# A change to a kernel

A Trainium2 kernel in raw Bass. Each change is traced through the code before it is run; then its result is given, and at the end why.

## The inputs

The reference program's inputs, by name, type and shape:

~~~text
x: float32 [16, 256, 256]
cond_1024: float32 [16, 256]
ctx_1024: float32 [16, 77, 256]
L0_xcond_ln_gamma: float32 [256]
L0_xcond_ln_beta: float32 [256]
L0_xcond_Wq: float32 [256, 256]
L0_xcond_Wk: float32 [256, 256]
L0_xcond_Wv: float32 [256, 256]
L0_xcond_router_W: float32 [768, 3]
L0_xcond_router_b: float32 [3]
L0_xcond_e_w1: float32 [3, 768, 512]
L0_xcond_e_b1: float32 [3, 512]
L0_xcond_e_w2: float32 [3, 512, 256]
L0_xcond_e_b2: float32 [3, 256]
L0_xcond_gate_w1: float32 [768, 256]
L0_xcond_gate_b1: float32 [256]
L0_xcond_gate_w2: float32 [256, 256]
L0_xcond_gate_b2: float32 [256]
L0_xcond_out_w: float32 [256, 256]
L0_xcond_out_b: float32 [256]
L1_xcond_W_mod: float32 [256, 1536]
L1_xcond_b_mod: float32 [1536]
L1_xcond_W_qkv: float32 [256, 768]
L1_xcond_b_qkv: float32 [768]
L1_xcond_W_proj: float32 [256, 256]
L1_xcond_b_proj: float32 [256]
L1_xcond_W_qc: float32 [256, 256]
L1_xcond_b_qc: float32 [256]
L1_xcond_W_kvc: float32 [256, 512]
L1_xcond_b_kvc: float32 [512]
L1_xcond_W_cproj: float32 [256, 256]
L1_xcond_b_cproj: float32 [256]
L1_xcond_W_mlp1: float32 [256, 1024]
L1_xcond_b_mlp1: float32 [1024]
L1_xcond_W_mlp2: float32 [1024, 256]
L1_xcond_b_mlp2: float32 [256]
L2_xcond_adaln_w: float32 [256, 1536]
L2_xcond_adaln_b: float32 [1536]
L2_xcond_qkv_w: float32 [256, 768]
L2_xcond_qkv_b: float32 [768]
L2_xcond_sa_proj_w: float32 [256, 256]
L2_xcond_sa_proj_b: float32 [256]
L2_xcond_q_w: float32 [256, 256]
L2_xcond_q_b: float32 [256]
L2_xcond_kv_w: float32 [256, 512]
L2_xcond_kv_b: float32 [512]
L2_xcond_ca_proj_w: float32 [256, 256]
L2_xcond_ca_proj_b: float32 [256]
L2_xcond_fc1_w: float32 [256, 1024]
L2_xcond_fc1_b: float32 [1024]
L2_xcond_fc2_w: float32 [1024, 256]
L2_xcond_fc2_b: float32 [256]
L3_xcond_ln1_g: float32 [256]
L3_xcond_ln1_b: float32 [256]
L3_xcond_aff1_w: float32 [256, 512]
L3_xcond_aff1_b: float32 [512]
L3_xcond_ln2_g: float32 [256]
L3_xcond_ln2_b: float32 [256]
L3_xcond_aff2_w: float32 [256, 512]
L3_xcond_aff2_b: float32 [512]
L3_xcond_sa_qw: float32 [256, 256]
L3_xcond_sa_qb: float32 [256]
L3_xcond_sa_kw: float32 [256, 256]
L3_xcond_sa_kb: float32 [256]
L3_xcond_sa_vw: float32 [256, 256]
L3_xcond_sa_vb: float32 [256]
L3_xcond_sa_ow: float32 [256, 256]
L3_xcond_sa_ob: float32 [256]
L3_xcond_ca_qw: float32 [256, 256]
L3_xcond_ca_qb: float32 [256]
L3_xcond_ca_kw: float32 [256, 256]
L3_xcond_ca_kb: float32 [256]
L3_xcond_ca_vw: float32 [256, 256]
L3_xcond_ca_vb: float32 [256]
L3_xcond_ca_ow: float32 [256, 256]
L3_xcond_ca_ob: float32 [256]
L3_xcond_ffn_w1: float32 [256, 1024]
L3_xcond_ffn_b1: float32 [1024]
L3_xcond_ffn_w2: float32 [1024, 256]
L3_xcond_ffn_b2: float32 [256]
~~~

## The kernel

This version passes the check below. Parts that the changes do not touch are left out, as marked.

~~~python
import numpy as np
NB, NT, D, NC_TOK = 16, 256, 256, 77
NH, HD = 16, 16
P = 128
TT, CC = NT // P, D // P
MLP = 1024
MC = MLP // P
NE, RH = 3, 512
# ... lines 9 to 15 stand in the diff
             "L3_xcond_sa_ow", "L3_xcond_ca_ow")
FEATURE_COLUMNS = {
    "L1_xcond_W_qkv": ((0, 2 * D),), "L1_xcond_b_qkv": ((0, 2 * D),),
    "L1_xcond_W_qc": ((0, D),), "L1_xcond_b_qc": ((0, D),),
    "L1_xcond_W_kvc": ((0, D),), "L1_xcond_b_kvc": ((0, D),),
    "L2_xcond_qkv_w": ((0, 2 * D),), "L2_xcond_qkv_b": ((0, 2 * D),),
    "L2_xcond_q_w": ((0, D),), "L2_xcond_q_b": ((0, D),),
    "L2_xcond_kv_w": ((0, D),), "L2_xcond_kv_b": ((0, D),),
    "L3_xcond_sa_qw": ((0, D),), "L3_xcond_sa_qb": ((0, D),), "L3_xcond_sa_kw": ((0, D),), "L3_xcond_sa_kb": ((0, D),),
    "L3_xcond_ca_qw": ((0, D),), "L3_xcond_ca_qb": ((0, D),), "L3_xcond_ca_kw": ((0, D),), "L3_xcond_ca_kb": ((0, D),),
}
TURNED = ("L0_xcond_Wq", "L0_xcond_Wk")
NU = 3 * NB
class Signal:
    def __init__(self, sem, per=1, step=1):
        self.sem, self.per, self.step = sem, per, step
    def at(self, u, k=None):
# ... lines 33 to 40 left out
class Bank:
    def __init__(self, ap):
        self.ap, self.semaphore, self.value = ap, None, 0
    def next_turn(self, signal, u, k=None):
        before = self.semaphore, self.value
        self.semaphore, self.value = signal.at(u, k)
        return before
def build(nc, t):
# ... lines 49 to 56 left out
    def scratch(name, shape):
        return nc.dram_tensor(name, shape, F32, kind="Internal").ap()
    xs = [scratch(f"x_after_L{i}", (NB, NT, D)) for i in range(3)] + [t["out"]]
    rows = [scratch("rows_L0", (NB, NE))] + [scratch(f"rows_L{i}", (NB, 4 * D)) for i in (1, 2, 3)]
# ... lines 61 to 68 left out
    with root, nc.allow_non_contiguous_dma(reason="bias vectors as columns, a few KB"):
# ... lines 70 to 72 left out
        eps5 = sbr("eps5", [P, 2])
        eps6 = sbr("eps6", [P, 2])
        condT = sbr("condT", [P, CC, NB])
        cond_siluT = sbr("cond_siluT", [P, CC, NB])
        bcols = [None] + [sbr(f"b_col{i}", [P, 16]) for i in (1, 2, 3)]
        tabs = [None] + [sbr(f"tab{i}", [P, NB, 8]) for i in (1, 2, 3)]
        def layer_buffers(stack, i):
            sb = buffers(stack)
            return dict(
                bv=sb(f"b_v{i}", [P, D]), boc=sb(f"b_oc{i}", [P, D]))
        W = dict(o=sbr("w_o", [P, CC, D]), oc=sbr("w_oc", [P, CC, D]))
        split = [None] + [scratch(f"split_L{i}", (12, P, 2 * CC * D)) for i in (1, 2, 3)]
# ... lines 85 to 91 stand in the diff
        s_w = [nc.alloc_semaphore(f"weights_L{L}") for L in range(4)]
        def layer_parts(L):
            if L == 1:
                g = lambda k: t["L1_xcond_" + k]
                return dict(qkv=[g("W_qkv")], o=g("W_proj"), qc=g("W_qc"), kvc=[g("W_kvc")], oc=g("W_cproj"),
                            w1=g("W_mlp1"), w2=g("W_mlp2"), bqkv=g("b_qkv"), bqc=g("b_qc"), bkvc=g("b_kvc"),
                            boc=g("b_cproj"), b1=g("b_mlp1"))
            if L == 2:
                g = lambda k: t["L2_xcond_" + k]
                return dict(qkv=[g("qkv_w")], o=g("sa_proj_w"), qc=g("q_w"), kvc=[g("kv_w")], oc=g("ca_proj_w"),
                            w1=g("fc1_w"), w2=g("fc2_w"), bqkv=g("qkv_b"), bqc=g("q_b"), bkvc=g("kv_b"),
                            boc=g("ca_proj_b"), b1=g("fc1_b"))
# ... lines 104 to 132 left out
        with nc.cleanup_on_exit(), ExitStack() as for_mixture:
# ... lines 134 to 137 left out
            mixture(nc, t, mix, layer_loads(1), s_w[1],
                    [own_load(1, k) for k in ("o", "oc")], pieces(1) + pieces(2) + pieces(3), split,
                    column_loads(1) + column_loads(2) + column_loads(3), cross_weights(1), kc_rows, vc_rows, ctT_rows,
                    column, xs[0], s_last, rows, consts, chunks, spread, by_tile, buffers)
        WT[0] = layer_buffers(root, 0)
        blocks(nc, t, xs, tabs, bcols, rows, ident, half, eps5, eps6, WT, s_w, n_w, layer_loads,
               W, W_in, split, own_load, kc_rows, vc_rows, ctT_rows, kl_rows, [cross_weights(L) for L in (2, 3)],
               chunks, column, spread, s_last, by_tile, buffers)
def mixture_buffers(nc, t, chunks, column, spread, buffers, stack):
# ... lines 147 to 158 left out
    for i, b in enumerate((t["L1_xcond_b_mod"], t["L2_xcond_adaln_b"])):
# ... lines 160 to 164 left out
    mix.update(x=[sb(f"m_x{i}", [P, TT, D]) for i in range(2)], xn=sb("m_xn", [P, TT, D]), nx=sb("m_nx", [P, CC, NT]),
               st=sb("m_st", [P, TT, 6]), mv=sb("m_mv", [P, TT, 2]), rstd=sb("m_rstd", [P, TT]),
               ctx=sb("m_ctx", [NC_TOK, D]), ctxT=sb("m_ctxT", [P, CC, NC_TOK]), kqT=sb("m_kqT", [P, CC, NC_TOK]),
               v=sb("m_v", [NC_TOK, D]), mx=sb("m_mx", [P, TT]), sm=sb("m_sm", [P, TT]), rs=sb("m_rs", [P, TT]),
               wgt=sb("m_wgt", [P, TT, NC_TOK]), wgtT=sb("m_wgtT", [NC_TOK, NT]), ar=sb("m_ar", [P, NB, NE]),
               lg=sb("m_lg", [P, TT, NE]), rmx=sb("m_rmx", [P, TT]), rsm=sb("m_rsm", [P, TT]),
               rex=sb("m_rex", [P, TT, NE]), evT=sb("m_evT", [P, CC, NT]),
               comb0=sb("m_comb0", [P, 2, 4, NT], F32R))
    S = signals(nc, "m",
                plain=dict(
                    xt=1, ctxt=1, kv=1, sc=1, wt=1, ev=1, lgp=1, hp=6, ep=NE, g1p=1, g2p=1, tm=1,
                    ctxT=1, vS=1, exp=1, wgtT=1, evT=1, evhi=1, nxhi=1, rexp=1, hs=6, g1s=1, th=1,
                    st=TT, mv=1, xn=1, nx=1, mx=2, rs=1, wn=1, lg=1, rmx=1, rrs=1, prob=1, hh=6, r=4 * NE,
                    gp=1, rg=1, tab=4,
# ... lines 179 to 185 stand in the diff
def prepare(nc, t, mix, rows, consts, chunks, column, spread, by_tile, buffers):
    from concourse import mybir
    from contextlib import ExitStack
    F32 = mybir.dt.float32
    ALU, ACT, AX = mybir.AluOpType, mybir.ActivationFunctionType, mybir.AxisListType
    S = mix["signals"]
    x, xn, nx, st, mv, rstd, ctx, ctxT, kqT, v = (mix[k] for k in (
        "x", "xn", "nx", "st", "mv", "rstd", "ctx", "ctxT", "kqT", "v"))
    mx, sm, rs, wgt, wgtT, ar, lg, rmx, rsm, rex, evT, comb = (mix[k] for k in (
        "mx", "sm", "rs", "wgt", "wgtT", "ar", "lg", "rmx", "rsm", "rex", "evT", "comb0"))
    ident, half, eps5, eps6, condT, cond_siluT, tabs = consts
    g = lambda k: t["L0_xcond_" + k]
    with ExitStack() as stack:
# ... lines 199 to 210 left out
        sem = nc.alloc_semaphore
# ... lines 212 to 236 left out
        def _(e):
# ... lines 238 to 242 left out
            for dst, src in mix["first"]:
                e.dma_start(dst, src).then_inc(s_first, 16)
            for dst, src in anchors:
                e.dma_start(dst, src).then_inc(s_anchor, 16)
            e.dma_start(w_router[:, :, :], chunks(g("router_W")[2 * D:3 * D, :])).then_inc(s_router, 16)
            for dst, src in later:
                e.dma_start(dst, src).then_inc(s_banchor, 16)
            e.dma_start(g1[:, :, :], chunks(g("gate_w1")[0:2 * D, :])).then_inc(s_g1, 16)
            for dst, src in mix["loads"]:
                e.dma_start(dst, src).then_inc(mix["ready"], 16)
# ... lines 253 to 532 left out
def mixture(nc, t, mix, loads_L1, s_w1, own_L1, raw_pieces, split, columns, cross, kc_rows, vc_rows, ctT_rows, column, x_out, s_last, rows, consts, chunks, spread, by_tile, buffers):
# ... lines 534 to 541 left out
    with ExitStack() as stack:
# ... lines 543 to 559 left out
        kv_k, kv_v = sb("m_kvk", [P, 2, CC, P], F32R), sb("m_kvv", [P, NH, VW])
        banks = [Bank(stack.enter_context(nc.psum_tensor(f"m_ps{i}", [P, 2, 256], F32))) for i in range(8)]
        fb, hb, eb, gb = banks[0:2], banks[2:5], banks[5:7], banks[7]
        groups = [(i + 1, j, w[:, j * D:(j + 1) * D])
                  for i, w in enumerate((t["L1_xcond_W_mod"], t["L2_xcond_adaln_w"])) for j in range(6)]
# ... lines 565 to 568 left out
        gates = [i for i, (layer, j, _) in enumerate(groups) if (layer, j) in row_biases]
        S = mix["signals"]
# ... lines 571 to 576 left out
        kv_stored = S["kts"]
# ... lines 578 to 585 left out
        def _(e):
# ... lines 587 to 632 left out
            def store(g):
                if live(g):
                    e.wait_ge(*S["y"].at(g))
                    e.dma_start(by_tile(x_out[g, :, :]), x[g % 3][:, :, :]).then_inc(S["store"].sem if g < NB - 1 else s_last, 16)
# ... lines 637 to 640 left out
                    e.dma_start(kv_w[:, :, j * n:(j + 1) * n], chunks(w[j])).then_inc(S["kw"].sem, 16)
                e.dma_start(kv_bk[:, :], column(bk)).then_inc(S["kw"].sem, 16)
                e.dma_start(kv_bv[:, :], spread(bv)).then_inc(S["kw"].sem, 16)
            def load_tile(w):
                if not live_tile(w):
                    return
                if w:
                    e.wait_ge(*S["ktt"].at(w - 1))
                n = tokens_of(w)
                e.dma_start(kv_x[0:n, :], context_rows[P * w:P * w + n, :]).then_inc(S["ktx"].sem, 16)
            def store_keys_values(w):
                if not live_tile(w):
# ... lines 653 to 662 stand in the diff
                if not live_tile(w):
                    return
                e.wait_ge(*S["ktT"].at(w))
                e.dma_start(ctT_rows[w, :, :], kv_xT[:, 0, :]).then_inc(S["ktc"].sem, 16)
            for n in range(2, N_ITER):
                p, f, g = n, n - 1, n - 2
                if n == 2:
                    load_group(1)
                    load_cross_weights()
                load_x(p)
                load_group(p)
                load_context(p)
# ... lines 675 to 677 left out
                if 2 <= n < 7:
                    for dst, src in loads_L1[n - 2::5]:
                        e.dma_start(dst, src).then_inc(s_w1, 16)
                if n >= 8:
                    for dst, src in columns[n - 8::N_ITER - 8]:
                        e.dma_start(dst, src).then_inc(S["col"].sem, 16)
                if n == 7:
                    for dst, src, signal in own_L1:
                        e.dma_start(dst, src).then_inc(signal.sem, 16)
# ... lines 687 to 694 left out
            e.wait_ge(*kv_stored.at(N_TILES - 1))
# ... lines 696 to 699 left out
        def _(e):
# ... lines 701 to 751 left out
            e.memset(kv_v[:, :, HD:HD + 1], 1.0).then_inc(S["ktone"].sem, 1)
# ... lines 753 to 769 left out
        def _(e):
# ... lines 771 to 875 left out
            def tile_keys_high(w):
# ... lines 877 to 880 left out
                if w:
                    e.wait_ge(*kv_stored.at(w - 1))
                else:
                    e.wait_ge(*S["kw"].at(0))
                for m in range(CC):
                    ac = e.activation(kv_k[:, 0, m, 0:n], gb.ap[:, 0, m * P:m * P + n], ACT.Identity,
# ... lines 887 to 910 left out
        def _(e):
# ... lines 912 to 1077 left out
            def tile_values(w):
# ... lines 1079 to 1082 left out
                if w:
                    e.wait_ge(*kv_stored.at(w - 1))
# ... lines 1085 to 1087 left out
                e.tensor_tensor(kv_v[0:n, :, 0:HD], gb.ap[0:n, 1, :].rearrange("p (h d) -> p h d", d=HD),
                                kv_bv[0:n, :].rearrange("p (h d) -> p h d", d=HD), ALU.add).then_inc(S["ktv"].sem, 1)
            def tile_keys_low(w):
# ... lines 1091 to 1094 left out
                for m in range(CC):
                    lo = e.scalar_tensor_tensor(kv_k[:, 1, m, 0:n], gb.ap[:, 0, m * P:m * P + n], kv_bk[:, m:m + 1],
                                                kv_k[:, 0, m, 0:n].bitcast(F32), ALU.add, ALU.subtract)
# ... lines 1098 to 1125 left out
        def _(e):
            def turn(bank, signal, u, k=None):
                sem, value = bank.next_turn(signal, u, k)
# ... lines 1129 to 1259 left out
            def tile_turned(w):
# ... lines 1261 to 1265 left out
                for i, src in enumerate((kv_x, kv_xn)):
                    for k in range(CC):
                        mm = e.transpose(gb.ap[:, i, k * P:k * P + n], src[0:n, k * P:(k + 1) * P], ident[0:n, 0:n])
# ... lines 1269 to 1308 left out
def blocks(nc, t, xs, tabs, bcols, rows, ident, half, eps5, eps6, WT, s_w, n_w, layer_loads, W, W_in, split, own_load, kc_rows, vc_rows, ctT_rows, kl_rows,
           late_cross, chunks, column, spread, s_last, by_tile, buffers):
# ... lines 1311 to 1314 left out
    SCALE = HD ** -0.5
    TERMS = ((0, 0), (1, 0), (0, 1))
    PARTS = ((0, 3), (3, 6), (6, 8))
    with ExitStack() as stack:
# ... lines 1319 to 1332 left out
        q_cat = [sb(f"q_cat{i}", [P, NPAIR, NT], F32R) for i in range(2)]
        k_cat = [sb(f"k_cat{i}", [P, NPAIR, NT], F32R) for i in range(2)]
# ... lines 1335 to 1343 left out
        qc_cat = sb("qc_cat", [P, NPAIR, NT], F32R)
        kc_cat = [sb(f"kc_cat{i}", [P, NPAIR, CPAD], F32R) for i in range(2)]
# ... lines 1346 to 1360 left out
        score = [Bank(stack.enter_context(nc.psum_tensor(f"score{i}", [P, 2, 512], F32))) for i in range(2)]
# ... lines 1362 to 1368 left out
        s_one, s_ones, s_sel, s_none = (nc.alloc_semaphore(k) for k in ("b_zeros", "b_ones", "b_sel", "b_none"))
        S = signals(nc, "b",
                    plain=dict(
                        Q_xt=1, Q_qp=1, Q_kp=1, V_vp=1, A_sp=NPAIR, A_mt=1, A_stp=NPAIR, A_pv=4, A_rb=1, T_op=1,
                        K_xt=1, K_qp=1, K_sp=3, K_mt=1, B_stp=4, B_pv=4, B_rb=1, B_op=1,
                        C_xt=1, C_hp=4, C_down=4,
                        Q_xT=1, Q_qh=1, Q_kh=1, A_mh=1, A_ex=NPAIR, A_ue=2,
                        K_xT=1, K_qh=1, K_mh=1, B_ex=4, B_ue=2, C_xT=1, C_h=4, C_hh=4, C_hl=4,
                        P_st=2, P_mv=1, P_xn=1, Q_ql=1, Q_kl=1, V_vs=1, A_mx=NPAIR, A_ml=1,
                        A_rc=1, A_rh=1, A_rl=1, A_on=1, T_og=1, T_st=2, T_mv=1, T_xn=1,
                        K_ql=1, K_mx=3, K_ml=1, B_rc=1, B_rh=1, B_rl=1, B_on=1, B_xc=1,
                        C_st=2, C_mv=1, C_xn=1, C_y=1,
                        P_ve=1, P_rstd=1, A_res=1, T_xb=1, T_ve=1, T_rstd=1,
                        K_res=1, C_ve=1, C_rstd=1, C_res=1, C_yo=1,
# ... lines 1383 to 1391 stand in the diff
        def layer(u):
            return u // NB + 1
        LATE = 2 * N_TILES
        def late(u, j):
            return u * 20 + j
        def live_late(u, j):
            return u >= 0 and j < 20 and late(u, j) < LATE
        def tile_of(q):
            return q // 2, q % 2, min(P, NB * NC_TOK - P * (q // 2))
        def weights_of(u):
            return WT[layer(u) % 2]
        def eps_of(u):
            return eps5 if layer(u) == 3 else eps6
        def slot(phase, i):
            return p_f[(i if phase == "A" else NPAIR + i) % 6]
        def slot_used(phase, u, i):
            if phase == "A" and i >= 6:
                return S["A_pv"].at(u, (i - 6) // 2 + 1)
            if phase == "A" and i < 2:
                return S["A_pv"].at(u - 1, (i + 6) // 2 + 1) if u else None
            if phase == "A" and u >= 2:
                return S["B_pv"].at(u - 2, i - 1)
            if phase == "A":
                return S["A_pv"].at(0, i // 2 + 1) if u else None
            return S["A_pv"].at(u + 1, (i + 2) // 2 + 1) if u + 1 < NU else S["B_pv"].at(u - 1, i + 1)
        block = stack.enter_context(nc.Block())
# ... lines 1418 to 1427 stand in the diff
                    if order[i] == 0:
                        copy_rows(dst, width, src, 0, i, signal)
            def low_rows(u, dst, width, src, low, order, signal):
                e.wait_ge(*low.at(u))
                for i in range(3):
                    if order[i] == 1:
                        copy_rows(dst, width, src, 1, i, signal)
            def max_out(u, mT, part, dst, ready, row):
# ... lines 1436 to 1442 stand in the diff
                elif u == NB - 1:
                    e.wait_ge(s_last, 16)
                e.dma_start(dst[:, :, :], by_tile(xs[layer(u) - 1][u % NB, :, :])).then_inc(signal.sem, 16)
            def row_load(u, dst, i, signal):
                e.dma_start(dst[:, :], rows[layer(u)][u % NB, i * D:(i + 1) * D].unsqueeze(0).to_broadcast([P, D])
                            ).then_inc(signal.sem, 16)
            def sums_out(u, sums, buf, evac, rc, signal):
                if not live(u):
                    return
                e.wait_ge(*evac.at(u))
                if u:
                    e.wait_ge(*rc.at(u - 1))
                e.dma_start(sums[:, :], buf[16::32, :, :, :].rearrange("g t c n -> g (t c n)")
                            ).then_inc(signal.sem, 16)
            def pack(u, buf, sums, signal):
# ... lines 1458 to 1460 left out
                for g in range(4):
                    e.dma_start(buf[32 * g + HD:32 * g + 2 * HD, 0, :, :],
                                buf[32 * g:32 * g + HD, 1, :, :]).then_inc(signal.sem, 16)
            def recips_out(u, dst, src, rh, rl, rb, signal):
# ... lines 1465 to 1471 left out
                e.dma_start(dst[0:NH, :].bitcast(F32), src[:, 0, :].bitcast(F32)).then_inc(signal.sem, 16)
                e.wait_ge(*rl.at(u))
                e.dma_start(dst[NH:2 * NH, :].bitcast(F32), src[:, 1, :].bitcast(F32)).then_inc(signal.sem, 16)
            def load_x(p):
                if not live(p):
                    return
                if p:
                    e.wait_ge(*S["Q_xl"].at(p - 1))
                x_load(p, x_a, S["P_x"])
            def query_rows_high(q):
                if not live(q):
# ... lines 1483 to 1488 stand in the diff
                    low_rows(q, q_cat[q % 2], NT, q_hl, S["Q_ql"], (0, 1, 0), S["Q_qcat"])
            def key_rows_high(q):
                if not live(q):
                    return
                if q == 0:
                    e.wait_ge(s_ones, 2)
                if q >= 2:
                    e.wait_ge(*S["A_stp"].at(q - 2))
                high_rows(q, k_cat[q % 2], NT, k_hl, S["Q_kh"], (0, 0, 1), S["Q_kcat"])
            def key_rows_low(q):
                if live(q):
                    low_rows(q, k_cat[q % 2], NT, k_hl, S["Q_kl"], (0, 0, 1), S["Q_kcat"])
# ... lines 1501 to 1510 left out
                    return
                if a:
                    e.wait_ge(*S["T_og"].at(a - 1))
                row_load(a, gate_a, 0, S["A_gate"])
            def load_cross_keys(a):
                if not live(a):
                    return
                if a >= 2:
                    e.wait_ge(*S["B_stp"].at(a - 2))
                elif a == 0:
                    e.wait_ge(s_ones, 2)
# ... lines 1522 to 1531 stand in the diff
                if a >= 2:
                    e.wait_ge(*S["B_pv"].at(a - 2))
                if a % NB == 0 and layer(a) > 1:
                    e.wait_ge(*S[f"L_vs{layer(a) - 2}"].at(N_TILES - 1))
                at = a % NB * NC_TOK
                e.dma_start(vc_s[a % 2][:, :, :].rearrange("k h c -> k (h c)"),
                            vc_rows[layer(a) - 1, at:at + NC_TOK, :]).then_inc(S[f"K_vs{a % 2}"].sem, 16)
            def late_load(u, j):
                q = late(u, j)
                if not live_late(u, j) or q % 2:
                    return
                w = q // 2
                if w >= 2:
                    e.wait_ge(*S["L_p"].at(q - 3))
                e.dma_start(late_xT[w % 2], ctT_rows[w, :, :]).then_inc(S[f"L_x{w % 2}"].sem, 16)
            def late_store(u, j):
                if not live_late(u, j):
                    return
                q = late(u, j)
                w, i, n = tile_of(q)
                e.wait_ge(*S["L_lo"].at(q))
                e.dma_start(kl_rows[i, :, :, :, P * w:P * w + n].rearrange("p a c n -> p (a c) n"),
# ... lines 1554 to 1571 stand in the diff
                    low_rows(a, qc_cat, NT, qc_hl, S["K_ql"], (0, 1, 0), S["K_qcat"])
            def load_mlp_bias(c):
                if not live(c):
                    return
                if c:
                    e.wait_ge(*S["C_res"].at(c - 1))
                row_load(c, bias_c, 3, S["C_bias"])
            def load_mlp_gate(d):
                if not live(d):
                    return
                if d:
                    e.wait_ge(*S["C_y"].at(d - 1))
                row_load(d, gate_c, 2, S["C_gate"])
            def store(d):
# ... lines 1586 to 1588 left out
                e.dma_start(by_tile(xs[layer(d)][d % NB, :, :]), y_c[:, :, :]).then_inc(S["C_store"].sem, 16)
            def self_max_rows_out(a, part):
                max_out(a, mT_a, part, q_cat[a % 2], S["A_ml" if part else "A_mh"], S["A_mrow"])
            def cross_max_rows_out(a, part):
                max_out(a, mT_b, part, qc_cat, S["K_ml" if part else "K_mh"], S["K_mrow"])
            def self_sums_out(a):
                sums_out(a, s_a, u_a, S["A_ue"], S["A_rc"], S["A_sum"])
            def cross_sums_out(b):
                sums_out(b, s_b, u_b, S["B_ue"], S["B_rc"], S["B_sum"])
            def self_recips_out(a):
                recips_out(a, rcat_a, r_a, S["A_rh"], S["A_rl"], S["A_rb"], S["A_rec"])
            def cross_recips_out(b):
                recips_out(b, rcat_b, r_b, S["B_rh"], S["B_rl"], S["B_rb"], S["B_rec"])
            def self_pack(a):
                pack(a, u_a, S["A_sum"], S["A_pack"])
            def cross_pack(b):
                pack(b, u_b, S["B_sum"], S["B_pack"])
# ... lines 1606 to 1672 left out
            e.wait_ge(*S["C_store"].at(NU - 1))
        @block.gpsimd
        def _(e):
            def bias_added(out, x, bias, signal):
                e.tensor_tensor(out[:, :, :], x[:, :, :], bias.unsqueeze(1).to_broadcast([P, TT, D]),
                                ALU.add).then_inc(signal.sem, 1)
            def rstd_of(u, bufs, eps, n, tiles, mv_done, applied, ve, done):
                _, mv, rstd = bufs
                e.wait_ge(*mv_done.at(u))
                if u:
                    e.wait_ge(*applied.at(u - 1))
                e.tensor_tensor(rstd[0:n, 0:tiles], mv[0:n, 0:tiles, 1], eps[0:n, 0:tiles],
                                ALU.add).then_inc(ve.sem, 1)
# ... lines 1686 to 1691 stand in the diff
            e.memset(rcat_a[:, :].bitcast(F32), 0.0).then_inc(s_ones, 1)
            e.memset(rcat_b[:, :].bitcast(F32), 0.0).then_inc(s_none, 1)
            picked = p_f[0][0:64, 0:2 * P].rearrange("s (c b d) -> s c b d", c=CC, b=8)
            e.memset(p_f[0][:, 0:2 * P], 0.0).then_inc(s_sel, 1)
            for h in range(2):
                e.wait_ge(s_sel, h + 1)
                e.affine_select(out=picked, in_=picked, compare_op=ALU.not_equal, fill=1.0, base=-16 * h,
                                pattern=[[-1, CC], [-2, 8], [0, HD]], channel_multiplier=1).then_inc(s_sel, 1)
            def mlp_rstd(c):
                if live(c):
                    rstd_of(c, st_c, eps_of(c), P, TT, S["C_mv"], S["C_xn"], S["C_ve"], S["C_rstd"])
            def self_rstd(q):
# ... lines 1704 to 1751 left out
            for i in range(2):
                e.memset(late_v[i][:, :, HD:HD + 1], 1.0).then_inc(S["L_one"].sem, 1)
# ... lines 1754 to 1767 left out
        def _(e):
# ... lines 1769 to 1775 left out
            def high_part(u, view, dst, at, ready, out, done):
# ... lines 1777 to 1779 left out
                for m in range(CC):
                    ac = e.activation(dst[:, 0, m, 0:view(m).shape[1]], view(m), ACT.Identity,
# ... lines 1782 to 1808 left out
            def max_high(u, mT, bank, mt, out, done):
# ... lines 1810 to 1812 left out
                e.activation(mT[:, 0, :], bank.ap[0:NH, 0, :], ACT.Copy).then_inc(done.sem, 1)
# ... lines 1814 to 1825 left out
            def cross_max_high(b):
                if live(b):
                    max_high(b, mT_b, B_KMT, S["K_mt"], S["K_mrow"], S["K_mh"])
            def self_max_high(m):
                if live(m):
                    max_high(m, mT_a, B_MT, S["A_mt"], S["A_mrow"], S["A_mh"])
# ... lines 1832 to 1847 left out
            def queries_high(q):
                if live(q):
                    high_part(q, lambda i: B_QQ.ap[:, i, :], q_hl, 0, S["Q_qp"], S["Q_qcat"], S["Q_qh"])
            def keys_high(q):
                if live(q):
                    high_part(q, lambda i: B_QK.ap[:, i, :], k_hl, 2, S["Q_kp"], S["Q_kcat"], S["Q_kh"])
# ... lines 1854 to 1860 left out
            def cross_queries_high(a):
                if live(a):
                    high_part(a, lambda i: B_KQ.ap[:, i, :], qc_hl, 4, S["K_qp"], S["K_qcat"], S["K_qh"])
# ... lines 1864 to 1867 left out
            def load_own(L, k):
                dst, src, signal = own_load(L, k)
                e.dma_start(dst, src).then_inc(signal.sem, 16)
            def late_high(u, j):
# ... lines 1872 to 1878 left out
                else:
                    e.wait_ge(*S["L_w"].at(0))
# ... lines 1881 to 1892 left out
            def load_late_weights():
                for i, (w, bk, bv) in enumerate(late_cross):
                    for j in range(len(w)):
                        n = w[j].shape[1]
                        for k in range(CC):
                            e.dma_start(late_w[i][k][:, j * n:(j + 1) * n], w[j][P * k:P * (k + 1), :]
                                        ).then_inc(S["L_w"].sem, 16)
                    e.dma_start(late_bk[:, i, :], column(bk)).then_inc(S["L_w"].sem, 16)
                    e.dma_start(late_bv[i][:, :], spread(bv)).then_inc(S["L_w"].sem, 16)
# ... lines 1902 to 1935 left out
            def next_rest(n):
                if n == 6:
                    e.wait_ge(*S["L_lo"].at(LATE - 1))
                if 6 <= n < 15:
                    for dst, src in layer_loads(2)[n - 6::9]:
                        e.dma_start(dst, src).then_inc(s_w[2], 16)
# ... lines 1942 to 1944 left out
                if NB + 7 <= n < NB + 16:
                    for dst, src in layer_loads(3)[n - NB - 7::9]:
                        e.dma_start(dst, src).then_inc(s_w[3], 16)
# ... lines 1948 to 2045 left out
        def _(e):
# ... lines 2047 to 2066 left out
            def low_part(u, view, dst, at, high, out, done):
# ... lines 2068 to 2070 left out
                for m in range(CC):
                    n = view(m).shape[1]
                    lo = e.scalar_tensor_tensor(dst[:, 1, m, 0:n], view(m), bcols[layer(u)][:, at + m:at + m + 1],
                                                dst[:, 0, m, 0:n].bitcast(F32), ALU.add, ALU.subtract)
# ... lines 2075 to 2090 left out
            def self_max(u, i):
# ... lines 2092 to 2096 left out
                e.tensor_reduce(m_a[:, :, i::NPAIR].rearrange("p t h -> p h t"),
# ... lines 2098 to 2109 left out
            def max_low(u, mT, bank, high, out, done):
# ... lines 2111 to 2113 left out
                e.tensor_tensor(mT[:, 1, :], bank.ap[0:NH, 0, :], mT[:, 0, :].bitcast(F32),
# ... lines 2115 to 2164 left out
            def cross_max_low(b):
                if live(b):
                    max_low(b, mT_b, B_KMT, S["K_mh"], S["K_mrow"], S["K_ml"])
            def self_max_low(m):
                if live(m):
                    max_low(m, mT_a, B_MT, S["A_mh"], S["A_mrow"], S["A_ml"])
            def self_recips(a):
                if live(a):
                    recips(a, s_a, rc_a, r_a, S["A_sum"], S["A_rec"], S["A_rc"], S["A_rh"], S["A_rl"])
            def cross_recips(b):
                if live(b):
                    recips(b, s_b, rc_b, r_b, S["B_sum"], S["B_rec"], S["B_rc"], S["B_rh"], S["B_rl"])
            def self_heads_normed(a):
                if live(a):
                    heads_normed(a, oT_a, B_RA, u_a, S["A_rb"], S["A_pack"], S["T_op"], S["A_on"])
            def cross_heads_normed(b):
                if live(b):
                    if b == 0:
                        e.wait_ge(*S["L_ks1"].at(N_TILES - 1))
                    heads_normed(b, oT_b, B_RB, u_b, S["B_rb"], S["B_pack"], S["B_op"], S["B_on"])
            def queries_low(q):
                if live(q):
                    low_part(q, lambda i: B_QQ.ap[:, i, :], q_hl, 0, S["Q_qh"], S["Q_qcat"], S["Q_ql"])
            def keys_low(q):
                if live(q):
                    low_part(q, lambda i: B_QK.ap[:, i, :], k_hl, 2, S["Q_kh"], S["Q_kcat"], S["Q_kl"])
            def cross_queries_low(a):
                if live(a):
                    low_part(a, lambda i: B_KQ.ap[:, i, :], qc_hl, 4, S["K_qh"], S["K_qcat"], S["K_ql"])
            def values_out(m):
# ... lines 2195 to 2201 left out
                e.tensor_tensor(v_s[:, :, :, 0:HD], B_V.ap[:, :, :].rearrange("p t (h d) -> p t h d", d=HD),
                                weights_of(m)["bv"][:, :].rearrange("p (h d) -> p h d", d=HD).unsqueeze(1)
                                .to_broadcast([P, TT, NH, HD]), ALU.add).then_inc(S["V_vs"].sem, 1)
            def late_values(u, j):
# ... lines 2206 to 2212 left out
                else:
                    e.wait_ge(*S["L_w"].at(0))
                    e.wait_ge(*S["L_one"].at(0))
                e.tensor_tensor(late_v[i][0:n, :, 0:HD], B_L[q].ap[0:n, 1, :].rearrange("p (h d) -> p h d", d=HD),
                                late_bv[i][0:n, :].rearrange("p (h d) -> p h d", d=HD), ALU.add)
# ... lines 2218 to 2222 left out
            def mlp_gated(d):
# ... lines 2224 to 2227 left out
                if d:
                    e.wait_ge(*S["C_store"].at(d - 1))
# ... lines 2230 to 2236 left out
                e.tensor_tensor(x_b[:, :, :], B_T.ap[:, :, :], x_b[:, :, :], ALU.add).then_inc(S["T_xb"].sem, 1)
            def cross_sum(b):
                if not live(b):
                    return
                e.wait_ge(*S["B_op"].at(b))
                e.wait_ge(*S["K_res"].at(b))
                if b:
                    e.wait_ge(*S["C_res"].at(b - 1))
                else:
                    e.wait_ge(*S["L_p"].at(LATE - 1))
                    e.wait_ge(*S["L_vs0"].at(N_TILES - 1))
# ... lines 2248 to 2253 stand in the diff
            def selection_out():
                e.wait_ge(s_sel, 3)
                e.tensor_copy(sel[:, :, :].rearrange("s c m -> s (c m)"), p_f[0][:, 0:2 * P]).then_inc(s_sel, 1)
            for bank in heads_banks:
                e.memset(bank.ap[:, :, :], 0.0)
            selection_out()
            for n in range(0, 57):
                self_max(n - 5, 1)
                cross_max_low(n - 7)
                self_recips(n - 6)
                late_values(n - 6, 9)
# ... lines 2265 to 2320 left out
        def _(e):
            def turn(bank, signal, u, k=None):
                sem, value = bank.next_turn(signal, u, k)
                if value:
                    e.wait_ge(sem, value)
            def turned(bank, src, done):
                for tt in range(TT):
                    for i in range(CC):
                        mm = e.transpose(bank.ap[:, i, tt * P:(tt + 1) * P], src[:, tt, i * P:(i + 1) * P], ident[:, :])
                mm.then_inc(done.sem, 1)
            def late_keys_values(u, j):
# ... lines 2332 to 2335 left out
                if q == 0:
                    e.wait_ge(*S["L_w"].at(0))
# ... lines 2338 to 2381 left out
                for i in range(CC):
                    mm = e.matmul(bank.ap[:, i, :], sel[:, i, :], rcat[:, :], start=True, stop=True)
                mm.then_inc(done.sem, 1)
            def self_plain(m, i):
                if not live(m):
                    return
                bank, qm, km = score[i % 2], q_cat[m % 2], k_cat[m % 2]
                if i == 0:
                    e.wait_ge(*S["Q_qcat"].at(m))
                    e.wait_ge(*S["Q_kcat"].at(m))
                turn(bank, S["A_mx"], m, i + 1)
# ... lines 2393 to 2400 stand in the diff
                    return
                bank, qa, ka = score[i % 2], q_cat[a % 2], k_cat[a % 2]
                if i == 0:
                    e.wait_ge(*S["A_mrow"].at(a))
                turn(bank, S["A_ex"], a, i + 1)
# ... lines 2406 to 2413 stand in the diff
                    return
                bank = heads_banks[i // 2]
                e.wait_ge(*S["A_ex"].at(a, 2 * i + 2))
                if i == 0:
                    e.wait_ge(*S["V_vs"].at(a))
                if i % 2 == 0:
                    turn(bank, S["A_ue"], a, i // 2 + 1)
                for kc in range(TT):
                    for j in range(2):
                        for hf in range(2):
                            g, pf = 2 * hf + j, slot("A", 2 * i + j)
                            at = hf * 512 + kc * NT
                            mm = e.matmul(bank.ap[32 * g:32 * g + VW, i % 2, :], v_s[:, kc, 8 * j + 2 * i + hf, :],
                                          pf[:, at:at + NT], start=(kc == 0), stop=(kc == TT - 1))
                mm.then_inc(S["A_pv"].sem, 1)
            def cross_plain(b, i):
                if not live(b):
                    return
                bank, (lo, hi) = B_KP[i], PARTS[i]
                if i == 0:
                    e.wait_ge(*S["K_qcat"].at(b))
                    e.wait_ge(*S[f"K_kcat{b % 2}"].at(b // 2))
                turn(bank, S["K_mx"], b, i + 1)
                for m in range(lo, hi):
                    for tt in range(TT):
# ... lines 2439 to 2446 stand in the diff
                    return
                bank = score[i % 2]
                if i == 0:
                    e.wait_ge(*S["K_mrow"].at(b))
                turn(bank, S["B_ex"], b, i + 1)
# ... lines 2452 to 2459 stand in the diff
                    return
                bank = heads_banks[i // 2]
                e.wait_ge(*S["B_ex"].at(b, i + 1))
                if i == 0:
                    e.wait_ge(*S[f"K_vs{b % 2}"].at(b // 2))
                if i % 2 == 0:
                    turn(bank, S["B_ue"], b, i // 2 + 1)
                for j in range(2):
                    for hf in range(2):
                        g, at = 2 * hf + j, hf * 512 + j * NT
                        mm = e.matmul(bank.ap[32 * g:32 * g + VW, i % 2, :], vc_s[b % 2][:, 8 * j + 2 * i + hf, :],
# ... lines 2471 to 2517 left out
            def self_recips_spread(a):
                if live(a):
                    recips_spread(a, B_RA, rcat_a, S["A_rec"], S["A_on"], S["A_rb"])
            def cross_recips_spread(b):
                if live(b):
                    recips_spread(b, B_RB, rcat_b, S["B_rec"], S["B_on"], S["B_rb"])
# ... lines 2524 to 2661 left out
                self_turned(n - 1)
def kernel(**inputs):
    import concourse.bacc as bacc
    from concourse import mybir
    from concourse.bass_utils import run_bass_kernel_spmd
    nc = bacc.Bacc("TRN2", target_bir_lowering=False, num_devices=1, dynamic_dma_scratch_size=1024)
    arrays, t = {}, {}
    for name in inputs:
        a = np.ascontiguousarray(inputs[name])
        if name in TURNED:
            a = np.ascontiguousarray(a.T)
        if name == "L0_xcond_e_w2":
# ... lines 2674 to 2682 stand in the diff
        t[name] = nc.dram_tensor(f"in_{name}_dram", a.shape, mybir.dt.from_np(a.dtype), kind="ExternalInput").ap()
    t["out"] = nc.dram_tensor("out_0_dram", (NB, NT, D), mybir.dt.float32, kind="ExternalOutput").ap()
    build(nc, t)
    r = run_bass_kernel_spmd(nc, [arrays], core_ids=[0])
    return r.results[0]["out_0_dram"]
~~~

## The check

Each version is built for the chip and then run in the instruction-level simulator with its race detector on. The run must end, and the outputs must be finite and agree with the reference within bounds. A version can fail by a data race, a semaphore race, a deadlock, NaN or inf, wrong values, a read of memory that it has not written, or a refusal by the build. The simulator fills memory that was never written with NaN and refuses most reads of bytes that still belong to an earlier tile. The race detector takes semaphore waits and drains, with what follows from them, as order. Queue order serves between TensorE's matmuls and transposes, except in the row-tile case below; on another engine it does not order a compute instruction's write after an earlier compute instruction's read, whatever the distance. It also counts as data races, when nothing orders them, two engines on one PSUM bank and 32-partition quadrant, reads included; two matmuls from different row tiles of one tiling mode into one bank and quadrant; and two Pool instructions in which different Q7 cores both read or both write the same 16 partitions, the cores being counted from each operand's start partition. A wait on an engine's compute instruction covers its earlier compute instructions. Most reads of SBUF or PSUM bytes last written under another tensor's name are refused, padding included.

## Change 1, to the kernel above

~~~diff
--- before.py
+++ after.py
@@ -9,7 +9,8 @@
 EC = NE * RH // P
 VW = 20
 NPAIR = NH // 2
-QROWS = 3 * HD
+PLAIN = 4 * HD - 1
+MAX_AT = (4 * HD - 1, 4 * HD - 5)
 CPAD = NC_TOK + 1
 N_TILES = -(-NB * NC_TOK // P)
 HEAD_ROWS = ("L1_xcond_W_proj", "L1_xcond_W_cproj", "L2_xcond_sa_proj_w", "L2_xcond_ca_proj_w",
@@ -85,7 +86,7 @@
         W_in = signals(nc, "w", {}, dict({f"{k}{i}": 1 for k in ("up", "down") for i in range(4)}, q=1, k=1, v=1, qc=1, o=1, oc=1))
         WT = [None, layer_buffers(root, 1)]
         s_last = nc.alloc_semaphore("last_x_after_L0")
-        kc_rows = scratch("cross_keys", (3, 2, HD, 3, NPAIR, NB * NC_TOK))
+        kc_rows = scratch("cross_keys", (3, 3, 2 * HD, NPAIR, NB * NC_TOK))
         vc_rows = scratch("cross_values", (3, NB * NC_TOK, NH * VW))
         ctT_rows = scratch("context_turned", (N_TILES, P, CC * P))
         kl_rows = scratch("late_keys", (2, P, 2, CC, NB * NC_TOK))
@@ -179,7 +180,7 @@
                     ve=1, rstd=1, nxlo=1, evlo=1, hl=6, y=1, cuthi=1, cutlo=1,
                     ktst=1, ktmv=1, ktve=1, ktrs=1, ktxn=1, ktt=1, ktT=1, ktp=1, kthi=1, ktv=1, ktlo=1, ktone=2),
                 dma=dict(x0=1, x1=1, x2=1, ctx=1, store=1, wtab0=1, wtab1=1, brow=2, orow=1, ar=1, raw0=1, raw1=1, cut0=1, cut1=1, col=1, kw=3, ktx=1, ktc=1,
-                         kts=7))
+                         kts=4))
     mix.update(signals=S)
     mix.update(loads=loads, ready=nc.alloc_semaphore("mixture_weights"), n_ready=16 * len(loads))
     return mix
@@ -653,10 +654,9 @@
                     return
                 n = tokens_of(w)
                 e.wait_ge(*S["ktlo"].at(w))
-                for hf in range(2):
-                    for j, part in enumerate((0, 0, 1)):
-                        e.dma_start(kc_rows[0, hf, :, j, :, P * w:P * w + n],
-                                    kv_k[hf::2, part, :, 0:n].bitcast(F32)).then_inc(kv_stored.sem, 16)
+                for j, part in enumerate((0, 0, 1)):
+                    e.dma_start(kc_rows[0, j, :, :, P * w:P * w + n],
+                                kv_k[:, part, :, 0:n].bitcast(F32)).then_inc(kv_stored.sem, 16)
                 e.dma_start(vc_rows[0, P * w:P * w + n, :], kv_v[0:n, :, :].rearrange("k h c -> k (h c)")
                             ).then_inc(kv_stored.sem, 16)
             def store_context(w):
@@ -1383,9 +1383,9 @@
                         Q_xh=1, Q_xl=1, K_xl=1, C_xh=1, C_xl=1,
                         L_p=1, L_hi=1, L_lo=1, L_zero=2, L_one=2),
                     dma=dict(P_x=1, A_x=1, A_bias=1, A_gate=1, C_bias=1, C_gate=1,
-                             Q_qcat=6, Q_kcat=6, A_mrow=2, A_sum=1, A_rec=2, A_pack=4, B_sum=1, B_rec=2, B_pack=4,
-                             K_qcat=6, K_kcat0=2, K_kcat1=2, K_vs0=1, K_vs1=1, K_mrow=2, C_store=1,
-                             L_w=10, L_x0=1, L_x1=1, L_ks0=1, L_ks1=1, L_kr0=6, L_kr1=6, L_vs0=1, L_vs1=1))
+                             Q_qcat=4, Q_kcat=3, A_mrow=2, A_sum=1, A_rec=2, A_pack=4, B_sum=1, B_rec=2, B_pack=4,
+                             K_qcat=4, K_kcat0=3, K_kcat1=3, K_vs0=1, K_vs1=1, K_mrow=2, C_store=1,
+                             L_w=10, L_x0=1, L_x1=1, L_ks0=1, L_ks1=1, L_kr0=3, L_kr1=3, L_vs0=1, L_vs1=1))
         N_ITER = NU + 47
         def live(u):
             return 0 <= u < NU
@@ -1418,10 +1418,10 @@
         @block.sync
         def _(e):
             def copy_rows(dst, width, src, part, i, signal):
-                for hf in range(2):
-                    at = 64 * hf + i
-                    e.dma_start(dst[at:at + QROWS:3, :, 0:width].bitcast(F32).rearrange("d (j c) n -> d j (c n)", c=CC),
-                                src[hf::2, part, :, 0:width].bitcast(F32)).then_inc(signal.sem, 16)
+                e.dma_start(dst[i::4, :, 0:width].bitcast(F32).rearrange("d (j c) n -> d j (c n)", c=CC),
+                            src[:, part, :, 0:width].bitcast(F32)).then_inc(signal.sem, 16)
+            def no_max_row(dst, signal):
+                e.dma_start(dst[MAX_AT[1]::64, :, :].bitcast(F32), dst[3::64, :, :].bitcast(F32)).then_inc(signal.sem, 16)
             def high_rows(u, dst, width, src, high, order, signal):
                 e.wait_ge(*high.at(u))
                 for i in range(3):
@@ -1436,7 +1436,7 @@
                 if not live(u):
                     return
                 e.wait_ge(*ready.at(u))
-                e.dma_start(dst[QROWS + part::64, :, :].bitcast(F32), mT[:, part, :].bitcast(F32)).then_inc(row.sem, 16)
+                e.dma_start(dst[MAX_AT[part]::64, :, :].bitcast(F32), mT[:, part, :].bitcast(F32)).then_inc(row.sem, 16)
             def x_load(u, dst, signal):
                 if layer(u) > 1:
                     e.wait_ge(*S["C_store"].at(u - NB))
@@ -1483,6 +1483,9 @@
                     return
                 if q >= 2:
                     e.wait_ge(*S["A_stp"].at(q - 2))
+                if q == 0:
+                    e.wait_ge(s_ones, 2)
+                no_max_row(q_cat[q % 2], S["Q_qcat"])
                 high_rows(q, q_cat[q % 2], NT, q_hl, S["Q_qh"], (0, 1, 0), S["Q_qcat"])
             def query_rows_low(q):
                 if live(q):
@@ -1522,10 +1525,9 @@
                 if a % NB == 0 and layer(a) > 1:
                     e.wait_ge(*S[f"L_kr{layer(a) - 2}"].at(0))
                 at = a % NB * NC_TOK
-                for hf in range(2):
-                    e.dma_start(kc_cat[a % 2][64 * hf:64 * hf + QROWS, :, 0:NC_TOK].bitcast(F32),
-                                kc_rows[layer(a) - 1, hf, :, :, :, at:at + NC_TOK].rearrange("d i m n -> (d i) m n")
-                                ).then_inc(S[f"K_kcat{a % 2}"].sem, 16)
+                for j in range(3):
+                    e.dma_start(kc_cat[a % 2][j::4, :, 0:NC_TOK].bitcast(F32),
+                                kc_rows[layer(a) - 1, j, :, :, at:at + NC_TOK]).then_inc(S[f"K_kcat{a % 2}"].sem, 16)
             def load_cross_values(a):
                 if not live(a):
                     return
@@ -1554,18 +1556,19 @@
                             late_k[i][:, :, :, 0:n].rearrange("p a c n -> p (a c) n").bitcast(F32)
                             ).then_inc(S[f"L_ks{i}"].sem, 16)
             def late_rows(u, k):
-                if u:
-                    return
-                i, hf, j = k // 6, k % 6 // 3, k % 3
-                if k % 6 == 0:
+                if u or k % 6 >= 3:
+                    return
+                i, j = k // 6, k % 3
+                if j == 0:
                     e.wait_ge(*S[f"L_ks{i}"].at(N_TILES - 1))
-                e.dma_start(kc_rows[i + 1, hf, :, j, :, :], kl_rows[i, hf::2, j // 2, :, :]
+                e.dma_start(kc_rows[i + 1, j, :, :, :], kl_rows[i, :, j // 2, :, :]
                             ).then_inc(S[f"L_kr{i}"].sem, 16)
             def cross_query_rows_high(a):
                 if not live(a):
                     return
                 if a:
                     e.wait_ge(*S["B_stp"].at(a - 1))
+                no_max_row(qc_cat, S["K_qcat"])
                 high_rows(a, qc_cat, NT, qc_hl, S["K_qh"], (0, 1, 0), S["K_qcat"])
             def cross_query_rows_low(a):
                 if live(a):
@@ -1686,6 +1689,9 @@
                 e.wait_ge(*ve.at(u))
                 e.tensor_tensor(rstd[0:n, 0:tiles], rstd[0:n, 0:tiles], half[0:n, 0:tiles],
                                 ALU.pow).then_inc(done.sem, 1)
+            e.wait_ge(s_last, 16)
+            e.memset(q_cat[1][:, :, :].bitcast(F32), 0.0)
+            e.memset(qc_cat[:, :, :].bitcast(F32), 0.0)
             e.memset(k_cat[1][:, :, :].bitcast(F32), -1.0)
             for cat in kc_cat:
                 e.memset(cat[:, :, :].bitcast(F32), -1.0)
@@ -2248,6 +2254,7 @@
                 e.tensor_tensor(x_c[:, :, :], B_OC.ap[:, :, :], res_b[:, :, :], ALU.add).then_inc(S["B_xc"].sem, 1)
             e.memset(v_s[:, :, :, :].rearrange("p t h c -> p (t h c)"), 0.0).then_inc(s_one, 1)
             e.wait_ge(s_last, 16)
+            e.memset(q_cat[0][:, :, :].bitcast(F32), 0.0)
             e.memset(k_cat[0][:, :, :].bitcast(F32), -1.0).then_inc(s_ones, 1)
             e.wait_ge(s_one, 1)
             e.memset(v_s[:, :, :, HD:HD + 1], 1.0)
@@ -2393,8 +2400,8 @@
                 for tt in range(TT):
                     for hf in range(2):
                         mm = e.matmul(bank.ap[:, hf, tt * NT:(tt + 1) * NT],
-                                      qm[64 * hf:64 * hf + QROWS, i, tt * P:(tt + 1) * P],
-                                      km[64 * hf:64 * hf + QROWS, i, :], start=True, stop=True)
+                                      qm[64 * hf:64 * hf + PLAIN, i, tt * P:(tt + 1) * P],
+                                      km[64 * hf:64 * hf + PLAIN, i, :], start=True, stop=True)
                 mm.then_inc(S["A_sp"].sem, 1)
             def self_scores(a, i):
                 if not live(a):
@@ -2406,8 +2413,8 @@
                 for kc in range(TT):
                     for hf in range(2):
                         mm = e.matmul(bank.ap[:, hf, kc * NT:(kc + 1) * NT],
-                                      ka[64 * hf:64 * hf + QROWS + 2, i, kc * P:(kc + 1) * P],
-                                      qa[64 * hf:64 * hf + QROWS + 2, i, :], start=True, stop=True)
+                                      ka[64 * hf:64 * hf + 64, i, kc * P:(kc + 1) * P],
+                                      qa[64 * hf:64 * hf + 64, i, :], start=True, stop=True)
                 mm.then_inc(S["A_stp"].sem, 1)
             def self_values(a, i):
                 if not live(a):
@@ -2439,8 +2446,8 @@
                         at = (TT * (m - lo) + tt) * CPAD
                         for hf in range(2):
                             mm = e.matmul(bank.ap[:, hf, at:at + CPAD],
-                                          qc_cat[64 * hf:64 * hf + QROWS, m, tt * P:(tt + 1) * P],
-                                          kc_cat[b % 2][64 * hf:64 * hf + QROWS, m, :], start=True, stop=True)
+                                          qc_cat[64 * hf:64 * hf + PLAIN, m, tt * P:(tt + 1) * P],
+                                          kc_cat[b % 2][64 * hf:64 * hf + PLAIN, m, :], start=True, stop=True)
                 mm.then_inc(S["K_sp"].sem, 1)
             def cross_scores(b, i):
                 if not live(b):
@@ -2452,8 +2459,8 @@
                 for j in range(2):
                     for hf in range(2):
                         mm = e.matmul(bank.ap[0:NC_TOK, hf, j * NT:(j + 1) * NT],
-                                      kc_cat[b % 2][64 * hf:64 * hf + QROWS + 2, 2 * i + j, 0:NC_TOK],
-                                      qc_cat[64 * hf:64 * hf + QROWS + 2, 2 * i + j, :], start=True, stop=True)
+                                      kc_cat[b % 2][64 * hf:64 * hf + 64, 2 * i + j, 0:NC_TOK],
+                                      qc_cat[64 * hf:64 * hf + 64, 2 * i + j, :], start=True, stop=True)
                 mm.then_inc(S["B_stp"].sem, 1)
             def cross_values(b, i):
                 if not live(b):
@@ -2674,9 +2681,9 @@
             a = np.ascontiguousarray(a.transpose(2, 0, 1).reshape(D, NE * RH))
         for at, n in FEATURE_COLUMNS.get(name, ()):
             lead, m = a.shape[:-1], n // P
-            part = a[..., at:at + n].reshape(*lead, m, P // HD, HD)
+            part = a[..., at:at + n].reshape(*lead, m, P // HD // 2, 2, HD)
             a = a.copy()
-            a[..., at:at + n] = np.swapaxes(part, -1, -2).reshape(*lead, n)
+            a[..., at:at + n] = np.moveaxis(part, -3, -1).reshape(*lead, n)
         if name in HEAD_ROWS:
             a = np.ascontiguousarray(a.reshape(2, 2, 2, 2, HD, D).transpose(1, 3, 0, 2, 4, 5).reshape(D, D))
         arrays[f"in_{name}_dram"] = a
~~~

### Trace

1. The hunks, in diff order.
 - Constants: `QROWS` = 48 goes; `PLAIN` = 63 and `MAX_AT` = (63, 59) come.
 - `kc_rows` becomes (3, 3, 32, 8, 1232) in DRAM.
 - Counts: `kts` 7→4; `Q_qcat` 6→4, `Q_kcat` 6→3, `K_qcat` 6→4, `K_kcat0/1` 2→3, `L_kr0/1` 6→3.
 - `store_keys_values`, `copy_rows`, `load_cross_keys` and `late_rows` use one DMA for both head halves.
 - `no_max_row` is new; it copies rows 3 and 67 to rows 59 and 123 of `q_cat` or `qc_cat`.
 - `max_out` writes rows 63/127 and 59/123.
 - `query_rows_high` and `cross_query_rows_high` call `no_max_row` before `high_rows`; the first also waits on `s_ones` at q = 0.
 - GpSimd waits on `s_last` and zeroes `q_cat[1]` and `qc_cat`; VectorE zeroes `q_cat[0]`.
 - The four score matmul loops use 63 or 64 rows.
 - The host column order is changed by `moveaxis`.

2. Host order against the copies. `reshape(m, 4, 2, 16)` has axes (m, j, hf, d); moving -3 to the end gives (m, hf, d, j), so a feature sits on partition 64hf + 4d + j of chunk m. `dst[i::4]` names 32 partitions 4r + i with r = 16hf + d. Source partitions run p = 4r + j, each with c = 0, 1. The destination view "d (j c) n" gives pair 2j + c. First element: p = 0 goes to row i, pair 0. Middle: p = 70 (r = 17, j = 2) goes to row 68 + i, pairs 4 and 5. Last: p = 127 (r = 31, j = 3) goes to row 124 + i, pairs 6 and 7. The old order had p = 8d + 2j + hf and the same pair, so heads and pairs keep their meaning.

3. DRAM keys. `kc_rows[0, j, :, :, ...]` is 32 × 8 × n and `kv_k[:, part, :, 0:n]` is 128 × 2 × n: 256n elements on both sides, in the same order. `late_rows` has 32 × 8 × 1232 against 128 × 2 × 1232, with j // 2 = 0, 0, 1. Loads put j at rows j, j+4, and so on. Terms: q carries (hi, lo, hi) and k carries (hi, hi, lo), the three products of `TERMS`. These agree.

4. Counts. `kts`: 3 key DMAs + 1 value DMA = 4. `Q_kcat`: two high + one low = 3. `Q_qcat`: one clear + two high + one low = 4, likewise `K_qcat`. `K_kcat`: 3 per unit of its parity. `late_rows` issues for k = 0, 1, 2 and 6, 7, 8, so `L_kr0` and `L_kr1` get 3 each. All totals match.

5. Do the spare rows give wrong sums? Rows 4d + 3 hold -1 in the key tensors and 0 in the query tensors. Plain scores read rows 0..62; row 59 holds the previous low maximum unless cleared, which `no_max_row` does from row 3, zero since the memset. Row 63 is outside. Scores read 64 rows, adding -max_hi and -max_lo, the other spares giving zero. The value question closes.

6. First writers. Matmul rows now include every spare row. `q_cat[0]` is zeroed on VectorE before the memset that increments `s_ones`; `q_cat[1]` and `qc_cat` on GpSimd before the `rcat_a` memset that increments it. The q = 0 wait for 2 covers both, since a wait on an engine's compute instruction covers its earlier compute instructions. The later q = 1 and cross copies are behind that wait on the sync queue. The added GpSimd memsets all start at partition 0, so cores keep their own 16 partitions. `s_last` is incremented by mixture, which does not wait on this block in any printed line.

7. Operand legality. Row starts 0 and 64 with 63 or 64 rows stay in the same row tiles as 48 or 50 did. `hf` selects a separate 2 KiB half of `[P, 2, 512]`, so the two row tiles write different banks. DMA strides are on dim 0. No new tensor takes SBUF.

8. Data hazard of the clear. For q ≥ 2 the wait is `S["A_stp"].at(q - 2)`, the last reader of that buffer. For cross it is `S["B_stp"].at(a - 1)`. Row 59 is rewritten by `max_out` only after the plain scores of the unit. The bytes are ordered.

9. Is the clear's increment ordered with the preceding unit's wait on the same semaphore? `self_plain(m, 0)` waits `S["Q_qcat"].at(m)`: 64 for m = 0, 128 for m = 1. Unit 0 posts 16 for the clear, 32 for the high rows, 16 for the low row. Formerly unit 1's first increment stood behind `e.wait_ge(*high.at(u))`, that is `Q_qh` of unit 1; `high_part` receives `S["Q_qcat"]`, evidently to protect `q_hl` from being rewritten while unit 0's copies read it, so that wait implied unit 0's count was complete. Now `no_max_row` is issued before it.

10. First trips. q = 0: clear, high rows, low row, reaching 64 when all land. q = 1: the condition `q >= 2` is false and `q == 0` is false, so no printed wait precedes the clear of `q_cat[1]`. It copies two short strips and posts 16 more. If unit 0's low row is still in flight, 48 + 16 = 64 and `self_plain(0, 0)` can pass with that row unlanded. The Trainium skill's DMA page warns of exactly this: two DMAs in flight on one semaphore can fill each other's count, and one issuing queue gives no completion order.

11. A middle trip, q = 20. The clear follows `A_stp.at(18)`, while the count in question is `Q_qcat.at(19)`. `A_stp` of 18 would imply it if TensorE issues `self_plain(19, 0)` before `self_scores(18, 7)`; that schedule is left out. The last, q = 47, is the same with 45 and 46.

12. Could another sync wait close q = 1? `self_max_rows_out(0, ...)` waits on `A_mh(0)`, which follows the plain scores of unit 0 and hence its `Q_qcat`. Its position relative to `query_rows_high(1)` lies in the omitted loop. The double buffering, with a wait only on unit q - 2, suggests that rows are prefetched ahead of that point, but does not prove it.

13. The cross clear: `B_stp.at(a - 1)` comes from scores after `cross_plain(a - 1, 0)` waited for `K_qcat.at(a - 1)`. That semaphore is safe; the self-attention one's printed wait is two units back.

14. Weighing. Layout, values, counts and initialisation hold together. The riskiest new access is the `Q_qcat` increment of `no_max_row`, moved ahead of the only printed wait that ordered it after the previous unit's total; at q = 1 nothing printed orders it. A semaphore race is forecast, with doubt because the omitted loop order could supply the edge.

Verdict before the run: it fails with a semaphore race (chance of passing: 42 in 100).

### Result

The version passed the check.

## Why change 1 passed

A near version failed with a data race:

~~~text
RaceCondition: Single-core race (core 0)
WRITE(q_cat1) without proper synchronization with prior op READ(m_x0) that updates last_x_after_L0 to 16, but this WRITE only waited on last_x_after_L0 >= 0. The prior op is SDMA packets on HWDGE queue of SP (qSPDynamicHW) engines 0,1,2,3,4,5,6,7,8,9,10,11,12,13,14,15 (#261 on engine 0).
Prior Instruction I-824 :  SP DMACopy wait:S[m_y]>=16 out=[dt.float32@x_after_L0_set+983040:[[256, 128], [32768, 2], [1, 256]]] in=[dt.float32@m_x0_set:[[512, 128], [256, 2], [1, 256]]] queue=qSPDynamicHW mode=Copy oob_is_err=True cce_op=AluOpType.bypass single_packet=False ant_dge_precooked=True  update:S[last_x_after_L0]+=16
[cut]
~~~

From that version to this one:

~~~diff
--- before.py
+++ after.py
@@ -1690,4 +1690,5 @@
                 e.tensor_tensor(rstd[0:n, 0:tiles], rstd[0:n, 0:tiles], half[0:n, 0:tiles],
                                 ALU.pow).then_inc(done.sem, 1)
+            e.wait_ge(s_last, 16)
             e.memset(q_cat[1][:, :, :].bitcast(F32), 0.0)
             e.memset(qc_cat[:, :, :].bitcast(F32), 0.0)
~~~

The easiest place to break is the new GpSimd clear, `e.memset(q_cat[1][:, :, :].bitcast(F32), 0.0)`. The near version's message names `WRITE(q_cat1)` against `READ(m_x0)`. The read is mixture's last store: `x[g % 3]` at g = 15 gives buffer 0, and it increments `s_last`. The write had waited on `last_x_after_L0 >= 0`, that is, not at all. That the pair conflicts shows `q_cat1` occupying bytes that `m_x0` held.

The only line that differs is `e.wait_ge(s_last, 16)` before the two added GpSimd memsets. A DMA's full 16 means that it has finished (skill page), so its read of `m_x0` is over before the clear starts. The `qc_cat` memset stands behind the same wait. VectorE's `q_cat[0]` memset stands behind a wait on `s_last` that was already there.

The clears then reach their readers through `s_ones`. Sync waits for 2 at q = 0, and the two increments come from the `k_cat[0]` memset and the later `rcat_a` memset. By the check's rule, a wait on an engine's compute instruction covers its earlier compute instructions.

The `Q_qcat` order that the trace feared also passed the check. The line giving that order is likely `max_out`'s wait on `A_mh`; no message names it.

On a chip. No chip run of this version is shown, and a pass in the simulator leaves that open.

The trace in hindsight. Step 10 was conditional: the count can be filled early only "If unit 0's low row is still in flight", and the order of the sync calls decides whether it can be. Step 12 had found a chain that could close it: `max_out` waits on `A_mh`, which follows `A_mt`, hence `self_plain(0, 0)` and its wait on `Q_qcat`. Step 14 and the verdict went wrong: they still forecast the race, resting on an order that the printed lines do not establish.

Step 6 passed over the real danger. It said that `s_last` "is incremented by mixture, which does not wait on this block", which tests only for a deadlock. It did not ask why the wait was added. In the printed code, `store` reads `x[g % 3]` and signals `s_last` at g = 15, and VectorE waits on `s_last` before its own clear in the same function. That pointed to reused SBUF.

The counts 64 and 128, and step 13's cross chain, recount correctly.

To carry over. When a change adds an early memset of a buffer that may reuse an earlier phase's SBUF, check that the engine issuing it waits for that phase's last DMA read. When a DMA joins a shared semaphore, treat a race as open until the issue order is known, and do not rank it as found.
